# A change to a kernel

A Trainium2 kernel in raw Bass. Each change is traced through the code before it is run; then its result is given, and at the end why.

## The inputs

From the reference program:

~~~python
kernel_name = 'mk_decoder_preln_d1_seqx_r4_79a0c9'
~~~

The reference program's inputs, by name, type and shape:

~~~text
x: float32 [4, 512, 512]
itok_BxS_13_99985: int32 [4, 512]
ctx_2048: float32 [4, 512, 512]
L0_attn_w_gate: float32 [2816, 512]
L0_attn_g_gate: float32 [512]
L0_attn_w_down: float32 [512, 1408]
L0_attn_g_down: float32 [1408]
L0_ffn_gate_w: float32 [8, 512]
L0_ffn_w_gate: float32 [8, 512, 352]
L0_ffn_w_up: float32 [8, 512, 352]
L0_ffn_w_down: float32 [8, 352, 512]
L0_ffn_sw_gate: float32 [512, 704]
L0_ffn_sw_up: float32 [512, 704]
L0_ffn_sw_down: float32 [704, 512]
~~~

## The kernel

This version passes the check below. Parts that the changes do not touch are left out, as marked.

~~~python
from collections import namedtuple
from contextlib import ExitStack
import numpy as np
import concourse.bass as bass
import concourse.mybir as mybir
F32, F16, BF16 = mybir.dt.float32, mybir.dt.float16, mybir.dt.bfloat16
I32 = mybir.dt.int32
ALU = mybir.AluOpType
ACT = mybir.ActivationFunctionType
AX = mybir.AxisListType
P = 128
D = 512
KD = D // P
N = 2048
T = N // P
IA = 1408
KI = IA // P
CW = 352
HALVES = 2
CA = IA // CW
E_B, E_C = 4, 8
J_B = T + E_B - 1
J_C = 2 * T + E_C - 1
VOCAB = 25000
PER_EXPERT = VOCAB // E_B
# ... lines 26 to 28 left out
SHARES = IS // IC
SLOT = KD * 2 * IC + (ICP // P) * D
LOADS_PER_SLOT = 4
CHUNK = SLOT // LOADS_PER_SLOT
SLOTS = SHARES + E_C
# ... lines 34 to 37 left out
SCALE_B, SCALE_C = 256.0, 64.0
R0 = 20
R1 = R0 + J_C
TILES = SHARES * T + J_C
PAIRS = T // 2
S_ROUNDS = PAIRS
SELS = 8
Step = namedtuple("Step", "t u h first")
def pipeline(engine, count, stages, begin=None, end=None, kind=None):
    todo = [(g, stage, *(span[0] if span else (0, count))) for g, stage, *span in stages]
    begin = min(g + lo for g, _, lo, _ in todo) if begin is None else begin
    end = max(g + hi for g, _, _, hi in todo) if end is None else end
    k_lo, k_hi = kind or (0, count)
    first = max(begin, max(g + max(lo, k_lo) + 2 for g, _, lo, _ in todo))
    turns = max(0, (min(end, min(g + min(hi, k_hi) for g, _, _, hi in todo)) - first) // 2)
    def straight(rounds):
        for r in rounds:
            for g, stage, lo, hi in todo:
                if lo <= r - g < hi:
                    stage(Step(r - g, (r - g) % 2, (r - g) // 2, r - g))
    if turns == 0:
        straight(range(begin, end))
        return
    straight(range(begin, first))
    with engine.Fori(0, turns) as i:
        for c in range(2):
            for g, stage, _, _ in todo:
                t = first + c - g
                stage(Step(i * 2 + t, t % 2, i + t // 2, t))
    straight(range(first + 2 * turns, end))
# ... lines 68 to 81 left out
def of_pair(stage, i):
    return lambda s: stage(Step(s.t * 2 + i, i, s.t, s.first * 2 + i))
def before(engine, sem, t, back, per=1):
# ... lines 85 to 87 left out
def build(nc, x, tok, wgate, wdown, ggate, gdown, ctxt, gatew, wmoe, out):
    ctx = ExitStack()
    with ctx:
        def sb(name, shape, dt):
            return ctx.enter_context(nc.sbuf_tensor(name, shape, dt))
        def sem(name):
            return ctx.enter_context(nc.semaphore(name))
        def two(name):
            return [sem(f"{name}{i}") for i in range(2)]
# ... lines 97 to 100 left out
        yB_d = dram("yB_d", (J_B * P, D), F32)
        yC_d = dram("yC_d", (J_C * P, D), F32)
        x3_d = dram("x3_d", (N, D), F32)
        w_hi = sb("w_hi", [P, SLOTS * SLOT], F16)
        w_lo = sb("w_lo", [P, SLOTS * SLOT], F16)
        class Carver:
            def __init__(self, tensor, slot, slots):
                self.flat, self.at, self.end = tensor, slot * SLOT, (slot + slots) * SLOT
            def take(self, n, dt):
                words = n * (2 if dt == F32 else 1)
                view = self.flat[:, self.at:self.at + words]
                self.at += words
                assert self.at <= self.end
                return view if dt == F16 else view.bitcast(dt)
        stage_hi, stage_lo = Carver(w_hi, 0, 4), Carver(w_lo, 0, 4)
        OG = 2 * IA
# ... lines 117 to 119 left out
        wgT = [tern_hi.take(OG, BF16) for _ in range(3)] + [tern_lo.take(OG, BF16)]
        wdT = tern_lo.take(KI * D, BF16)
        a6h, a6l, a9h, a9l = Carver(w_hi, 6, 1), Carver(w_lo, 6, 1), Carver(w_hi, 9, 1), Carver(w_lo, 9, 1)
        xin = [a6h.take(D, F32) for _ in range(2)]
        xcen = [a6h.take(D, F32) for _ in range(2)]
        xq = [a6l.take(D, BF16) for _ in range(2)]
        xqT = [a6l.take(D, BF16) for _ in range(2)]
# ... lines 127 to 132 stand in the diff
        sil = [ah.take(CW, F32) for _ in range(2)]
        gd = ah.take(IA, F32)
        squares = ah.take(IA, BF16)
        qd = [al.take(IA, BF16) for _ in range(2)]
        qdT = [al.take(IA, BF16) for _ in range(2)]
        xres = [al.take(D, F32) for _ in range(2)]
# ... lines 139 to 147 left out
        yS = [s9l.take(D, F32) for _ in range(2)]
        rowsS = [s9l.take(2 * D, F16) for _ in range(2)]
        fh, fl = Carver(w_hi, SHARES, 2), Carver(w_lo, SHARES, 2)
        xF = [fh.take(D, F32) for _ in range(4)]
        yF = [[fl.take(D, F32) for _ in range(4)] for _ in range(2)]
        wstage = [sb(f"wstage{i}", [P, CHUNK], F32) for i in range(2)]
        rows = [sb(f"rows{i}", [P, 2 * D], F16) for i in range(2)]
        hT = [sb(f"hT{i}", [P, 2 * KD, P], F16) for i in range(2)]
# ... lines 156 to 165 stand in the diff
        asum = sb("asum", [P, KD + 2], F32)
        wmean = sb("wmean", [P, 2], F32)
        wm127 = sb("wm127", [P, 2], F32)
        winv = sb("winv", [P, 2], F32)
        tokI, tokF = sb("tokI", [P, T], I32), sb("tokF", [P, T], F32)
        gw32 = sb("gw32", [P, KD * E_C], F32)
# ... lines 172 to 182 left out
        cg = [sb(f"cg{i}", [P, 1], F32) for i in range(2)]
        stats1 = sb("stats1", [P, 6], F32)
        mv1 = sb("mv1", [P, 2], F32)
        var1 = sb("var1", [P, 1], F32)
# ... lines 187 to 206 stand in the diff
        idx = [sb(f"idx{i}", [P, 1], I32) for i in range(2)]
        idf = [[sb(f"idf{c}{i}", [P, 1], I32) for i in range(4)] for c in range(2)]
        logits = sb("logits", [P, T, E_C], F32)
        m12 = sb("m12", [P, 2, T], F32)
        wsum = sb("wsum", [P, T], F32)
        wtop = [sb(f"wtop{c}", [P, T], F32) for c in range(2)]
        banks = ctx.enter_context(nc.psum_tensor("banks", [P, 8, 512], F32))
        def bank(b, n=512, at=0):
            return banks[:, b, at:at + n]
# ... lines 216 to 235 left out
        xr_in, x1_out, hb_out = two("xr_in"), two("x1_out"), two("hb_out")
        x1_done, st1, mo1, rs1 = sem("x1_done"), sem("st1"), sem("mo1"), sem("rs1")
        smA_s, smG_s, smB_s = sem("smA_s"), sem("smG_s"), sem("smB_s")
        h_done, hi_done, lo_done = sem("h_done"), sem("hi_done"), sem("lo_done")
        ctx_in, ctx_hi, ctx_lo = two("ctx_in"), sem("ctx_hi"), sem("ctx_lo")
# ... lines 241 to 247 stand in the diff
        s_x, s_idx, s_y = two("s_x"), sem("s_idx"), two("s_y")
        s_x2, s_st, s_mo, s_rs, s_small = sem("s_x2"), sem("s_st"), sem("s_mo"), sem("s_rs"), sem("s_small")
        s_h, s_hi, s_lo, s_x2out, s_hout = sem("s_h"), sem("s_hi"), sem("s_lo"), two("s_x2out"), two("s_hout")
# ... lines 251 to 253 left out
        c_idx, c_shared, c_rows, c_T, c_ev = sem("c_idx"), two("c_shared"), two("c_rows"), sem("c_T"), sem("c_ev")
        c_gu, c_sil, c_p, c_pT = sem("c_gu"), sem("c_sil"), sem("c_p"), sem("c_pT")
        c_hi_s, c_lo_s, c_dn, c_yev, c_out = sem("c_phi"), sem("c_plo"), sem("c_dn"), sem("c_yev"), two("c_out")
        sh_x, sh_out = sem("sh_x"), sem("sh_out")
        f_idx, f_a, f_o = sem("f_idx"), sem("f_a"), sem("f_o")
        f_x, f_y, f_out = ([sem(f"{n}{i}") for i in range(4)] for n in ("f_x", "f_y", "f_out"))
        CTX = 2 * D
# ... lines 261 to 266 left out
        def alone(engine, name, s, value):
            engine.wait_ge(s, value)
            engine.sem_inc(passed[name], 1)
        def slot_9_free(engine):
            engine.wait_ge(s_lg, T)
            engine.wait_ge(s_hi, T)
            engine.wait_ge(s_lo, T)
            for u in range(2):
# ... lines 275 to 286 stand in the diff
            sp.dma_start(tokI[:], tok[:]).then_inc(tok_in, 16)
            sp.dma_start(gg, ggate.broadcast_to([P, D])).then_inc(gains_in, 16)
            sp.dma_start(gw32[:], gatew[:]).then_inc(gains_in, 16)
# ... lines 290 to 305 left out
            def load_ctx(s):
                before(sp, ctx_lo, s.t, 2)
                sp.dma_start(wstage[s.u][:, 0:CTX], ctxt[:, bass.ds(s.t * CTX, CTX)]).then_inc(ctx_in[s.u], 16)
# ... lines 309 to 318 left out
            sp.dma_start(gd, gdown.broadcast_to([P, IA])).then_inc(gd_in, 16)
            pipeline(sp, T, stages, begin=-2)
            def load_w(q, u, wait):
                if wait:
                    sp.wait_ge(wlo_done, q - 1)
                sp.dma_start(wstage[u][:], wmoe[bass.ds(q * P, P), :]).then_inc(w_in[u], 16)
            def b_load(s):
                if isinstance(s.t, int) and s.t < 2:
                    sp.wait_ge(ctx_lo, CTX_CHUNKS)
                load_w(s.t, s.u, not (isinstance(s.t, int) and s.t < 2))
# ... lines 329 to 336 stand in the diff
                sp.dma_start(xS[s.u], tiles(x1_d, s.t)).then_inc(s_x[s.u], 16)
            def s_storex2(s):
                sp.wait_ge(s_x2, s.t + 1)
# ... lines 340 to 349 left out
            def c_rows_in(s):
# ... lines 351 to 353 left out
                if isinstance(s.t, int) and tile == 1:
                    sp.wait_ge(b_T, J_B)
                sp.wait_ge(c_T, results_before(s))
                sp.dma_start(rows[s.u][:], tiles(hC_d, tile)).then_inc(c_shared[s.u], 16)
            def c_sum_in(s):
# ... lines 359 to 361 left out
                if isinstance(s.t, int) and s.t == 0:
                    sp.wait_ge(b_out[0], 16 * ((J_B + 1) // 2))
                if isinstance(s.t, int) and s.first == R1 + (R1 - J_C) % SHARES:
                    sp.wait_ge(c_out[0], 16 * ((J_C + 1) // 2))
                if not (isinstance(s.t, int) and s.t == 0):
                    alone(sp, "sp", sh_out, tile * 16)
                sp.dma_start(yrow[0][:], tiles(x2_d, tile)).then_inc(sh_x, 16)
            def c_store(s):
                if routed(s):
                    sp.wait_ge(c_yev, results_before(s) + 1)
                    sp.dma_start(tiles(yC_d, s.t - R0), yrow[s.u][:]).then_inc(c_out[s.u], 16)
# ... lines 373 to 381 left out
            w_rest = (0, W_REST)
            pipeline(sp, TILES, [(W_LAG - 1, s_loadw, w_rest), (-1, of_pair(s_stored, 0), pairs), (-1, of_pair(s_stored, 1), pairs),
# ... lines 384 to 388 left out
                     end=S_ROUNDS)
# ... lines 390 to 392 left out
            def f_load(s):
# ... lines 394 to 397 left out
                for i in range(2):
                    slot, t = odd * 2 + i, pair * 2 + i
# ... lines 400 to 402 left out
            def f_store(s):
                pair, odd, _ = output_pair(s)
# ... lines 405 to 412 left out
        def _(pool):
# ... lines 414 to 442 left out
            def gains(s, half):
                at = slice(half * IA // HALVES, (half + 1) * IA // HALVES)
# ... lines 445 to 450 left out
            def small_g(s):
# ... lines 452 to 457 left out
                pool.tensor_scalar(w[:, 0:1], ssq[s.u][:], 1.0 / IA, EPS_RMS, ALU.mult, ALU.add).then_inc(smG_s, 1)
# ... lines 459 to 461 left out
                pool.tensor_scalar(w[:, 2:3], gmax[s.u][:], w[:, 1:2], EPS_Q, ALU.mult, ALU.max).then_inc(smG_s, 1)
# ... lines 463 to 465 left out
            def h_lo(s):
# ... lines 467 to 469 left out
                pool.tensor_tensor(rows[s.u][:, D:2 * D], hA, rows[s.u][:, 0:D], ALU.subtract).then_inc(lo_done, 1)
            pipeline(pool, T, [(-2, small_x), (1, small_g), (3, small_b), (0, lambda s: gains(s, 0)),
                               (0, lambda s: gains(s, 1)), (3, h_lo)])
            def gather(s, order, done, index, inv, dst, table, t0=0):
                pool.tensor_copy(index[s.u][:], inv[:, bass.ds(s.t - t0, 1)]).then_inc(order, 1)
                alone(pool, "pool", order, s.t + (1 - t0))
                pool.indirect_dma_start(out=dst[s.u][:] if dst is rows else dst[s.u], out_offset=None, in_=table[:, :],
                                        in_offset=bass.IndirectOffsetOnAxis(ap=index[s.u][:], axis=0)).then_inc(done[s.u], 16)
            for u in range(2):
                pool.wait_ge(hb_out[u], 16 * HALF)
            pool.wait_ge(routeB, 1)
            def b_gather(s):
# ... lines 482 to 484 left out
                gather(s, b_idx, b_rows, idx, invB, rows, hB_d)
            pipeline(pool, J_B, [(-1, b_gather)])
            for u in range(2):
                pool.wait_ge(b_out[u], 16 * ((J_B + 1 - u) // 2))
                pool.wait_ge(b_rows[u], 16 * ((J_B + 1 - u) // 2))
            def s_gather(s):
# ... lines 491 to 502 stand in the diff
            pool.wait_ge(routeC, 1)
            def c_gather(s):
                alone(pool, "pool", c_T, results_before(s) - (0 if isinstance(s.t, int) and s.t == R0 else 1))
                if not (isinstance(s.t, int) and s.t < R0 + 2):
                    alone(pool, "pool", c_rows[s.u], (s.h - R0 // 2) * 16)
                gather(s, c_idx, c_rows, idx, invC, rows, hC_d, R0)
            pipeline(pool, TILES, [(-1, c_gather, (R0, R1))], kind=(R0, R1))
            for u in range(2):
                pool.wait_ge(c_out[u], 16 * ((J_C + 1 - u) // 2))
            def f_gather(s):
                pair, odd, turn = output_pair(s)
                for i in range(2):
                    slot, n = odd * 2 + i, pair * 2 + i
                    if not (isinstance(pair, int) and pair < 2):
# ... lines 517 to 523 stand in the diff
                                                in_offset=bass.IndirectOffsetOnAxis(ap=idf[c][slot][:], axis=0)).then_inc(f_y[slot], 16)
            pipeline(pool, TILES, [(1, f_gather, last)])
        @block.scalar
        def _(act):
# ... lines 528 to 533 left out
            act.activation(gw_hi[:], gw32[:], ACT.Copy, scale=SCALE_C).then_inc(gw_done, 1)
            def x_round(s):
# ... lines 536 to 538 left out
                act.activation(xmag[s.u], xcen[s.u], ACT.Copy, bias=MAGIC, scale=cx[s.u][:]).then_inc(x_mag, 1)
            def x_evac(s):
                act.wait_ge(x_T, s.t + 1)
                before(act, gu_done, s.t, 2, CA)
                act.copy(xqT[s.u], bank(4, 256).bitcast(BF16)).then_inc(x_ev, 1)
            def silu(s, c):
# ... lines 545 to 549 left out
                act.activation(sil[c % 2], bank(c % 2, CW), ACT.Silu, scale=dqx[s.u][:]).then_inc(sil_done, 1)
            def dequant_x(s):
# ... lines 552 to 555 left out
                act.activation(dqx[s.u][:], smA[s.u][:, 2:3], ACT.Copy, scale=wm127[:, 0:1]).then_inc(x_dq, 1)
# ... lines 557 to 560 left out
            def square(s):
# ... lines 562 to 577 left out
            def ctx_split(s):
                act.wait_ge(ctx_in[s.u], (s.h + 1) * 16)
                at = bass.ds(s.t * CTX, CTX)
                act.activation(c_hi[:, at], wstage[s.u][:, 0:CTX], ACT.Copy, scale=SCALE_B).then_inc(ctx_hi, 1)
            act.wait_ge(means_done, 1)
            for k in range(KD):
                act.activation(wg32[k], wg32[k], ACT.Copy, bias=MAGIC, scale=winv[:, 0:1]).then_inc(round_done, 1)
# ... lines 585 to 589 left out
            for half in range(2):
                at = slice(half * OG, (half + 1) * OG)
                act.activation(wdT[:, at], wd32[:, at], ACT.Abs, accum_out=asum[:, KD + half:KD + half + 1]).then_inc(abs_done, 1)
            pipeline(act, T, stages, begin=0, end=1)
            act.wait_ge(means_done, 2)
            for half in range(2):
                at = slice(half * OG, (half + 1) * OG)
                act.activation(wd32[:, at], wd32[:, at], ACT.Copy, bias=MAGIC, scale=winv[:, 1:2]).then_inc(round_done, 1)
            pipeline(act, T, stages, begin=1)
            def split_hi(s, first=0):
                act.wait_ge(w_in[s.u], (s.h + (first // 2 + 1)) * 16)
                act.activation(w_hi[:, bass.ds((s.t + first) * CHUNK, CHUNK)], wstage[s.u][:], ACT.Copy,
                               scale=SCALE_C).then_inc(whi_done, 1)
            def b_evac(s):
                act.wait_ge(b_T, s.t + 1)
                before(act, b_t, s.t, 2)
                act.copy(hT[s.u][:].rearrange("p a n -> p (a n)"), bank(0).bitcast(F16)).then_inc(b_ev, 1)
            def b_silu(s):
                act.wait_ge(b_t, s.t + 1)
                before(act, b_aT, s.t, 2)
                act.activation(bs[s.u], bank(1 + s.u), ACT.Silu, scale=1.0 / SCALE_B).then_inc(b_sil, 1)
            def b_split(s):
                act.wait_ge(b_aT, s.t + 1)
                before(act, b_y, s.t, 2)
                act.copy(bpT[s.u][:, 0, :], bank(3)).then_inc(b_hi, 1)
# ... lines 615 to 623 stand in the diff
                before(act, s_T, s.t, 2)
                if isinstance(s.t, int) and s.t == 2:
                    act.wait_ge(c_T, 1)
                act.copy(rowsS[s.u][:, 0:D], hS).then_inc(s_hi, 1)
            def s_evac(s):
                act.wait_ge(s_T, s.t + 1)
                before(act, s_lg, s.t, 1)
                act.copy(hTS.rearrange("p a n -> p (a n)"), bank(0).bitcast(F16)).then_inc(s_ev, 1)
            def s_w(s):
# ... lines 633 to 638 stand in the diff
                act.wait_ge(c_T, results_before(s) + 1)
                if not (isinstance(s.t, int) and s.t == 0):
                    two_ago = routed(s) and not (isinstance(s.t, int) and s.t == R0)
                    act.wait_ge(c_gu, s.t - 1 if two_ago else s.t)
                act.copy(hT[s.u][:].rearrange("p a n -> p (a n)"), bank(0).bitcast(F16)).then_inc(c_ev, 1)
            def c_silu(s):
                act.wait_ge(c_gu, s.t + 1)
                before(act, c_pT, s.t, 1)
                act.activation(cs[:, 0:IC], bank(1 + s.u, IC), ACT.Silu, scale=1.0 / SCALE_C).then_inc(c_sil, 1)
            def c_split(s):
                act.wait_ge(c_pT, s.t + 1)
                before(act, c_dn, s.t, 1)
                act.copy(cpT[:, 0, :], bank(5, ICP)).then_inc(c_hi_s, 1)
            act.wait_ge(b_y, J_B)
            w_rest = (0, W_REST)
# ... lines 654 to 656 left out
            beside_stages = [(0, c_silu), (-1, c_evac), (0, c_split), (W_LAG, s_w, w_rest)]
            pipeline(act, TILES, beside_stages, begin=S_ROUNDS, end=S_ROUNDS + 2)
            act.wait_ge(exp_done, 1)
            act.activation(rt[:], rt[:], ACT.Exp).then_inc(exp_done, 1)
            pipeline(act, TILES, beside_stages, begin=S_ROUNDS + 2, end=R0, kind=(0, R0))
            pipeline(act, TILES, [(0, c_silu), (-1, c_evac), (0, c_split)], begin=R0, kind=(R0, R1))
        @block.vector
        def _(dve):
            r = [0]
            def step(ins):
# ... lines 667 to 677 stand in the diff
                step(dve.tensor_copy(rank[:, :, 0:E], rank_sums.rearrange("p (t e) -> p t e", e=E)))
# ... lines 679 to 718 stand in the diff
            dve.tensor_copy(eyeH[:], eyeF[:]).then_inc(const_steps, 1)
# ... lines 720 to 734 stand in the diff
                dve.bn_stats(stats[s.u][:], xin[s.u]).then_inc(x_stats, 1)
            def x_moments(s):
                alone(dve, "dve", x_stats, s.t + 1)
                dve.bn_aggr(mv[s.u][:], stats[s.u][:]).then_inc(x_mom, 1)
            def x_center(s):
# ... lines 740 to 743 left out
                dve.scalar_tensor_tensor(out=xcen[s.u], in0=xin[s.u], scalar=mv[s.u][:, 0:1], in1=gg,
                                         op0=ALU.subtract, op1=ALU.mult).then_inc(x_cen, 1)
            def x_absmax(s):
                dve.wait_ge(x_cen, s.t + 1)
                dve.tensor_reduce(xmax[s.u][:], xcen[s.u], AX.X, ALU.max, apply_absolute_value=True).then_inc(x_max, 1)
# ... lines 749 to 752 left out
            def x_factor(s):
                dve.wait_ge(x_rec, s.t + 1)
                dve.tensor_scalar(cx[s.u][:], cx[s.u][:], smA[s.u][:, 1:2], 127.0, ALU.mult, ALU.mult).then_inc(x_small, 1)
# ... lines 756 to 759 left out
            def g_factor(s):
                dve.wait_ge(g_rec, s.t + 1)
                dve.tensor_scalar(cg[s.u][:], cg[s.u][:], smG[s.u][:, 1:2], 127.0, ALU.mult, ALU.mult).then_inc(g_small, 1)
            def x_int(s):
                dve.wait_ge(x_mag, s.t + 1)
                before(dve, x_T, s.t, 2)
                dve.tensor_scalar(xq[s.u], xmag[s.u], MAGIC, 127.0, ALU.subtract, ALU.min).then_inc(x_q, 1)
# ... lines 767 to 804 left out
            def ctx_rest(s):
                dve.wait_ge(ctx_hi, s.t + 1)
                at = bass.ds(s.t * CTX, CTX)
# ... lines 808 to 815 left out
            dve.scalar_tensor_tensor(out=gw_lo[:], in0=gw32[:], scalar=SCALE_C, in1=gw_hi[:],
                                     op0=ALU.mult, op1=ALU.subtract).then_inc(gw_done, 1)
# ... lines 818 to 823 left out
            def ternary(dst, rounded, n):
                dve.wait_ge(round_done, n + 1)
                dve.tensor_scalar(dst, rounded, MAGIC, 1.0, ALU.subtract, ALU.min).then_inc(clip_done, 1)
# ... lines 827 to 833 left out
            for half in range(2):
                at = slice(half * OG, (half + 1) * OG)
                ternary(wdT[:, at], wd32[:, at], KD + half)
            pipeline(dve, T, stages, begin=1)
            def split_lo(s, first=0):
                at = bass.ds((s.t + first) * CHUNK, CHUNK)
                dve.wait_ge(whi_done, s.t + (first + 1))
                dve.scalar_tensor_tensor(out=w_lo[:, at], in0=wstage[s.u][:], scalar=SCALE_C, in1=w_hi[:, at],
                                         op0=ALU.mult, op1=ALU.subtract).then_inc(wlo_done, 1)
            def b_prod(s):
                dve.wait_ge(b_sil, s.t + 1)
                dve.tensor_tensor(bs[s.u], bank(1 + s.u), bs[s.u], ALU.mult).then_inc(b_a, 1)
            def b_rest(s):
                dve.wait_ge(b_hi, s.t + 1)
                dve.tensor_tensor(bpT[s.u][:, 1, :], bank(3), bpT[s.u][:, 0, :], ALU.subtract).then_inc(b_lo, 1)
            def b_rows_out(s):
# ... lines 850 to 858 stand in the diff
                dve.scalar_tensor_tensor(out=xS[s.u], in0=yS[s.u], scalar=1.0 / SCALE_B ** 2, in1=xS[s.u],
                                         op0=ALU.mult, op1=ALU.add).then_inc(s_x2, 1)
                dve.wait_ge(s_x2, s.t + 1)
                before(dve, s_rs, s.t, 1)
                dve.bn_stats(stats1[:], xS[s.u]).then_inc(s_st, 1)
                alone(dve, "dve", s_st, s.t + 1)
# ... lines 865 to 867 left out
            def norm2(s):
# ... lines 869 to 871 left out
                dve.tensor_scalar(hS, xS[s.u], mv1[:, 0:1], rstd1[:], ALU.subtract, ALU.mult).then_inc(s_h, 1)
            def s_rest(s):
                dve.wait_ge(s_hi, s.t + 1)
                dve.tensor_tensor(rowsS[s.u][:, D:2 * D], hS, rowsS[s.u][:, 0:D], ALU.subtract).then_inc(s_lo, 1)
            def keep_logits(s):
# ... lines 877 to 886 stand in the diff
            def c_rest(s):
                dve.wait_ge(c_hi_s, s.t + 1)
                dve.tensor_tensor(cpT[:, 1, :], bank(5, ICP), cpT[:, 0, :], ALU.subtract).then_inc(c_lo_s, 1)
            def c_rows_out(s):
                if not routed(s):
                    tile, half = shared_part(s)
                    if half == SHARES - 1:
                        dve.wait_ge(c_dn, s.t + 1)
                        dve.wait_ge(sh_x, (tile + 1) * 16)
                        dve.scalar_tensor_tensor(out=yrow[0][:], in0=bank(6), scalar=1.0 / SCALE_C ** 2, in1=yrow[0][:],
                                                 op0=ALU.mult, op1=ALU.add).then_inc(c_yev, 1)
                    return
                dve.wait_ge(c_dn, s.t + 1)
                if isinstance(s.t, int) and s.t == R0:
                    dve.wait_ge(sh_out, R0 // SHARES * 16)
                    dve.wait_ge(b_out[1], 16 * (J_B // 2))
                if not (isinstance(s.t, int) and s.t < R0 + 2):
                    dve.wait_ge(c_out[s.u], (s.h - R0 // 2) * 16)
# ... lines 905 to 950 stand in the diff
                pair, odd, turn = output_pair(s)
                slot, n = odd * 2 + i, pair * 2 + i
                terms = ((yF[0][slot], wtop[0][:, bass.ds(n, 1)], f_a), (yF[1][slot], wtop[1][:, bass.ds(n, 1)], f_o))
                dve.wait_ge(f_x[slot], (turn + 1) * 16)
                dve.wait_ge(f_y[slot], (turn + 1) * 32)
                for k, (term, factor, done) in enumerate(terms):
                    if k > 0:
                        dve.wait_ge(f_a, n + 1)
                    dve.scalar_tensor_tensor(out=xF[slot], in0=term, scalar=factor, in1=xF[slot],
                                             op0=ALU.mult, op1=ALU.add).then_inc(done, 1)
            pipeline(dve, TILES, [(0, c_prod), (2, lambda s: f_sum(s, 0), last), (0, c_rest), (1, c_rows_out),
                                  (2, lambda s: f_sum(s, 1), last)], begin=R1 + 2)
        @block.tensor
        def _(pe):
# ... lines 965 to 976 stand in the diff
            route_sums(E_B, 0, 6)
            route_inverse(bank(7, J_B), J_B, range(T), T, 0)
            pe.wait_ge(abs_done, KD)
            pe.wait_ge(routeB, 1)
            pe.matmul(bank(7, KD, 128), onesF[:], asum[:, 0:KD], start=True, stop=True).then_inc(tot_done, 1)
# ... lines 982 to 987 left out
            def gate_up(s, c):
# ... lines 989 to 994 left out
                for half in range(2):
                    at = half * IA + c * CW
# ... lines 997 to 1091 left out
            def c_gate_up(s):
# ... lines 1093 to 1095 left out
                slot = slot_of(s)
# ... lines 1097 to 1106 left out
            def c_down(s):
# ... lines 1108 to 1112 left out
                slot = slot_of(s)
# ... lines 1114 to 1118 left out
            pe.wait_ge(wlo_done, SHARES * LOADS_PER_SLOT)
            pe.wait_ge(b_yev, J_B)
            pe.wait_ge(pad_done, 1)
            pipeline(pe, TILES, [(0, c_gate_up), (0, of_pair(s_router, 1), pairs), (-1, lambda s: s_turn(s, 0), pairs), (1, c_down),
                                 (-1, of_pair(s_router, 0), pairs), (-1, c_turn), (0, c_turn_p),
                                 (-1, lambda s: s_turn(s, 1), pairs)], end=S_ROUNDS)
            pipeline(pe, TILES, c_stages, begin=S_ROUNDS, end=S_ROUNDS + 3)
            pe.wait_ge(s_lgev, T)
            route_sums(E_C, 2, 7)
            pipeline(pe, TILES, c_stages, begin=S_ROUNDS + 3, end=S_ROUNDS + 4)
# ... lines 1129 to 1135 stand in the diff
            pipeline(pe, TILES, c_stages, begin=R0, kind=(R0, R1))
def layouts(x, tok, w_gate, g_gate, w_down, g_down, ctx, gate_w, we_gate, we_up, we_down, sw_gate, sw_up, sw_down):
    def steps(w):
        return w.reshape(-1, P, w.shape[1]).transpose(1, 0, 2)
    def padded(w, rows):
        return np.concatenate([w, np.zeros((rows - w.shape[0], w.shape[1]), w.dtype)])
    def slot(gate, up, down):
# ... lines 1143 to 1145 left out
    slots = [slot(sw_gate[:, a], sw_up[:, a], sw_down[a]) for a in parts]
# ... lines 1147 to 1172 left out
~~~

## The check

Each version is built for the chip and then run in the instruction-level simulator with its race detector on. The run must end, and the outputs must be finite and agree with the reference within bounds. A version can fail by a data race, a semaphore race, a deadlock, NaN or inf, wrong values, a read of memory that it has not written, or a refusal by the build. The simulator fills memory that was never written with NaN and refuses most reads of bytes that still belong to an earlier tile.

## Change 1, to the kernel above

~~~diff
--- before.py
+++ after.py
@@ -127,6 +127,7 @@
         xmag = [a6l.take(D, F32) for _ in range(2)]
         gg = a9h.take(D, F32)
         hA = a9l.take(D, F32)
+        eyeB, onesF, iotaI = a9l.take(P, BF16), a9l.take(P, F32), a9l.take(P, F32).bitcast(I32)
         ah, al = Carver(w_hi, 0, 4), Carver(w_lo, 0, 4)
         sw = [ah.take(IA, F32) for _ in range(2)]
         swg = [ah.take(IA, F32) for _ in range(2)]
@@ -156,10 +157,8 @@
         yrow = [sb(f"yrow{i}", [P, D], F32) for i in range(2)]
         cs = sb("cs", [P, ICP], F32)
         cpT = sb("cpT", [P, 2, ICP], F16)
-        eyeF, eyeH, eyeB = sb("eyeF", [P, P], F32), sb("eyeH", [P, P], F16), sb("eyeB", [P, P], BF16)
-        onesF = sb("onesF", [P, P], F32)
+        eyeF, eyeH = sb("eyeF", [P, P], F32), sb("eyeH", [P, P], F16)
         onesH, triH = sb("onesH", [P, P], F16), sb("triH", [P, P], F16)
-        iotaI = sb("iotaI", [P, P], I32)
         iotaF = sb("iotaF", [P, P], F32)
         tokidI, tokid = sb("tokidI", [P, T], I32), sb("tokid", [P, T], F32)
         powh = sb("powh", [P, 1], F32)
@@ -187,20 +186,21 @@
         rstd1 = sb("rstd1", [P, 1], F32)
         W2 = T * E_C
         oh = sb("oh", [P, T, E_C], F16)
-        oh12 = [sb(f"oh{c}_", [P, T, E_C], F32) for c in range(2)]
-        ohsum = sb("ohsum", [P, T + 1, E_C], F16)
+        oh12 = sb("oh12", [P, 2, T, E_C], F32)
+        zeroH = sb("zeroH", [P, 1, E_C], F16)
         rank = sb("rank", [P, T + 1, E_C], F32)
         rt = sb("rt", [P, T, E_C], F32)
-        rt2 = sb("rt2", [P, T, E_C], F32)
+        rt2 = sb("rt2", [P, 2, T, E_C], F32)
+        upto = sb("upto", [P, E_C, E_C], F32)
+        cmpJ = sb("cmpJ", [P, J_C * E_C], F32)
         eI = sb("eI", [P, E_C], I32)
         eF = sb("eF", [P, 3, E_C], F32)
-        rI = sb("rI", [P, 2, T], I32)
-        rF = sb("rF", [P, 4, T], F32)
-        posF = sb("posF", [P, T], F32)
-        posB = sb("posB", [P, T], I32)
-        posC = [sb(f"posC{c}", [P, T], I32) for c in range(2)]
-        selR = [sb(f"selR{i}", [P, P], F16) for i in range(SELS)]
-        selJ = [sb(f"selJ{i}", [P, J_C], F16) for i in range(SELS)]
+        rI = sb("rI", [P, 2, 2, T], I32)
+        rF = sb("rF", [P, 4, 2, T], F32)
+        posF = sb("posF", [P, 2, T], F32)
+        posB, posC = sb("posB", [P, 1, T], I32), sb("posC", [P, 2, T], I32)
+        selR = sb("selR", [P, SELS, P], F16)
+        selJ = sb("selJ", [P, SELS * J_C], F16)
         jF = sb("jF", [P, J_C], F32)
         invB, invC = sb("invB", [P, J_B], I32), sb("invC", [P, J_C], I32)
         expB, expC = sb("expB", [P, J_B], I32), sb("expC", [P, J_C], I32)
@@ -241,7 +241,7 @@
         route = sem("route")
         route_mm, sel_done, inv_mm = sem("route_mm"), sem("sel_done"), sem("inv_mm")
         routeB, routeC = sem("routeB"), sem("routeC")
-        w_in, whi_done, wlo_done = two("w_in"), sem("whi_done"), sem("wlo_done")
+        w_in, whi_done, w_scaled, wlo_done = two("w_in"), sem("whi_done"), sem("w_scaled"), sem("wlo_done")
         b_idx, b_rows, b_T, b_ev = sem("b_idx"), two("b_rows"), sem("b_T"), sem("b_ev")
         b_t, b_sil, b_a, b_aT = sem("b_t"), sem("b_sil"), sem("b_a"), sem("b_aT")
         b_hi, b_lo, b_y, b_yev, b_out = sem("b_hi"), sem("b_lo"), sem("b_y"), sem("b_yev"), two("b_out")
@@ -275,12 +275,12 @@
                 engine.wait_ge(s_hout[u], 16 * HALF)
                 engine.wait_ge(s_x2out[u], 16 * HALF)
         last = (TILES - PAIRS, TILES)
-        W_B = (SLOTS - 3) * LOADS_PER_SLOT
+        W_B = J_B // 2 * 2
         W_REST = CHUNKS - W_B
         W_FREE = W_REST - LOADS_PER_SLOT
-        W_LAG = S_ROUNDS - 2
+        W_LAG = -2
         pairs = (0, PAIRS)
-        assert W_B <= 2 * J_B and W_LAG + W_REST <= R0
+        assert W_LAG + W_FREE >= S_ROUNDS and W_LAG + W_REST <= R0
         block = ctx.enter_context(nc.Block())
         @block.sync
         def _(sp):
@@ -329,8 +329,7 @@
             def b_store(s):
                 sp.wait_ge(b_yev, s.t + 1)
                 sp.dma_start(tiles(yB_d, s.t), yrow[s.u][:]).then_inc(b_out[s.u], 16)
-            w_pairs = (0, W_B // 2)
-            pipeline(sp, J_B, [(1, b_store), (-1, of_pair(b_load, 0), w_pairs), (-1, of_pair(b_load, 1), w_pairs)])
+            pipeline(sp, J_B, [(-1, b_load, (0, W_B)), (1, b_store)])
             def s_load(s):
                 before(sp, s_x2out[s.u], s.h, 1, 16)
                 before(sp, s_h, s.t, 2)
@@ -491,12 +490,19 @@
                 if not (isinstance(s.t, int) and s.t < 2):
                     alone(pool, "pool", s_x2, s.t - 1)
                     alone(pool, "pool", s_y[s.u], s.h * 16)
-                gather(s, s_idx, s_y, idx, posB, yS, yB_d)
+                gather(s, s_idx, s_y, idx, posB[:, 0], yS, yB_d)
             def s_rstd(s):
                 alone(pool, "pool", s_mo, s.t + 1)
                 rsqrt_chain(s_small, s.t, mv1[:, 1:2], EPS_LN, var1[:], rstd1[:], s_rs)
-            pipeline(pool, PAIRS, [(-2, of_pair(s_rstd, 0)), (-3, of_pair(s_gather, 0)), (-2, of_pair(s_rstd, 1)),
-                                   (-3, of_pair(s_gather, 1))])
+            def s_w(s):
+                if isinstance(s.t, int) and s.t == W_FREE:
+                    slot_9_free(pool)
+                alone(pool, "pool", w_scaled, s.t + 1)
+                at = bass.ds((s.t + W_B) * CHUNK, CHUNK)
+                pool.tensor_tensor(w_lo[:, at], wstage[s.u][:], w_hi[:, at], ALU.subtract).then_inc(wlo_done, 1)
+            pipeline(pool, R0, [(-2, of_pair(s_rstd, 0), pairs), (-3, of_pair(s_gather, 0), pairs), (-2, of_pair(s_rstd, 1), pairs),
+                                (-3, of_pair(s_gather, 1), pairs), (W_LAG, s_w, (0, W_REST))], end=S_ROUNDS)
+            pipeline(pool, R0, [(W_LAG, s_w, (0, W_REST))], begin=S_ROUNDS)
             for u in range(2):
                 pool.wait_ge(s_hout[u], 16 * HALF)
                 pool.wait_ge(s_y[u], 16 * HALF)
@@ -517,7 +523,7 @@
                         alone(pool, "pool", f_o, n - 3)
                         alone(pool, "pool", f_y[slot], turn * 32)
                     for c in range(2):
-                        pool.tensor_copy(idf[c][slot][:], posC[c][:, bass.ds(n, 1)]).then_inc(f_idx, 1)
+                        pool.tensor_copy(idf[c][slot][:], posC[:, c, bass.ds(n, 1)]).then_inc(f_idx, 1)
                     alone(pool, "pool", f_idx, n * 2 + 2)
                     for c in range(2):
                         pool.indirect_dma_start(out=yF[c][slot], out_offset=None, in_=yC_d[:, :],
@@ -615,9 +621,7 @@
             act.wait_ge(z_done, T)
             act.wait_ge(x1_out[0], 16 * HALF)
             act.wait_ge(x1_out[1], 16 * HALF)
-            w_pairs = (0, W_B // 2)
-            pipeline(act, J_B, [(-1, b_evac), (0, of_pair(split_hi, 0), w_pairs), (0, b_silu), (0, b_split),
-                                (0, of_pair(split_hi, 1), w_pairs)])
+            pipeline(act, J_B, [(-1, b_evac), (0, b_silu), (0, b_split), (0, split_hi, (0, W_B))])
             def s_split(s):
                 act.wait_ge(s_h, s.t + 1)
                 before(act, s_hout[s.u], s.h, 1, 16)
@@ -633,6 +637,8 @@
                 if isinstance(s.t, int) and s.t == W_FREE:
                     slot_9_free(act)
                 split_hi(s, W_B)
+                act.wait_ge(whi_done, s.t + (W_B + 1))
+                act.activation(wstage[s.u][:], wstage[s.u][:], ACT.Copy, scale=SCALE_C).then_inc(w_scaled, 1)
             def c_evac(s):
                 if rows_slot(s) != s.u:
                     return
@@ -667,11 +673,8 @@
                 r[0] += 1
                 ins.then_inc(route, 1)
                 dve.wait_ge(route, r[0])
-            def routing(experts, tiles_, chosen, inv, experts_of, pos, done, rank_sums, inv_sums, n_mm, n_inv, n_sel, beside):
-                E = experts
-                step(dve.memset(ohsum[:, 0, 0:E], 0.0))
-                for t in range(T):
-                    step(dve.tensor_tensor(ohsum[:, t + 1, 0:E], ohsum[:, t, 0:E], oh[:, t, 0:E], ALU.add))
+            def routing(experts, tiles_, choices, inv, experts_of, pos, done, rank_sums, inv_sums, n_mm, n_inv, n_sel, beside):
+                E, C = experts, choices
                 dve.sem_inc(route_mm, 1)
                 beside()
                 dve.wait_ge(route_mm, n_mm + 2)
@@ -679,40 +682,48 @@
                 step(dve.tensor_scalar(eI[:, 0:E], rank[:, T, 0:E], float(P - 1), None, ALU.add))
                 step(dve.tensor_scalar(eI[:, 0:E], eI[:, 0:E], 7, None, ALU.logical_shift_right))
                 step(dve.tensor_copy(eF[:, 0, 0:E], eI[:, 0:E]))
-                step(dve.tensor_copy(eF[:, 1, 0:E], eF[:, 0, 0:E]))
-                for e in range(1, E):
-                    step(dve.tensor_tensor(eF[:, 1, e:e + 1], eF[:, 1, e:e + 1], eF[:, 1, e - 1:e], ALU.add))
+                square = cmpJ[:, 0:E * E].rearrange("p (a e) -> p a e", e=E)
+                step(dve.tensor_tensor(square, upto[:, 0:E, 0:E], eF[:, 0:1, 0:E].broadcast_to([P, E, E]), ALU.mult))
+                step(dve.tensor_reduce(eF[:, 1, 0:E], square, AX.X, ALU.add))
                 step(dve.tensor_tensor(eF[:, 2, 0:E], eF[:, 1, 0:E], eF[:, 0, 0:E], ALU.subtract))
-                step(dve.tensor_scalar(jF[:, 0:tiles_], iotaF[:, 0:tiles_], eF[:, 1, 0:1], None, ALU.is_ge))
-                for e in range(1, E):
-                    step(dve.scalar_tensor_tensor(out=jF[:, 0:tiles_], in0=iotaF[:, 0:tiles_], scalar=eF[:, 1, e:e + 1],
-                                                  in1=jF[:, 0:tiles_], op0=ALU.is_ge, op1=ALU.add))
+                ended = cmpJ[:, 0:tiles_ * E].rearrange("p (j e) -> p j e", e=E)
+                each_j = iotaF[:, 0:tiles_].rearrange("p (j a) -> p j a", a=1).broadcast_to([P, tiles_, E])
+                step(dve.tensor_tensor(ended, each_j, eF[:, 1:2, 0:E].broadcast_to([P, tiles_, E]), ALU.is_ge))
+                step(dve.tensor_reduce(jF[:, 0:tiles_], ended, AX.X, ALU.add))
                 step(dve.tensor_scalar(experts_of[:], jF[:, 0:tiles_], float(E - 1), None, ALU.min))
                 beside()
-                for c, one in enumerate(chosen):
-                    step(dve.tensor_tensor(rt2[:, :, 0:E], one[:, :, 0:E], rank[:, 0:T, 0:E], ALU.mult))
-                    step(dve.tensor_reduce(rF[:, 0, :], rt2[:, :, 0:E], AX.X, ALU.add))
-                    step(dve.tensor_tensor(rt2[:, :, 0:E], one[:, :, 0:E], eF[:, 2:3, 0:E].broadcast_to([P, T, E]), ALU.mult))
-                    step(dve.tensor_reduce(rF[:, 1, :], rt2[:, :, 0:E], AX.X, ALU.add))
-                    step(dve.tensor_copy(rI[:, 0, :], rF[:, 0, :]))
-                    step(dve.tensor_scalar(rI[:, 1, :], rI[:, 0, :], 7, None, ALU.logical_shift_right))
-                    step(dve.tensor_copy(rF[:, 2, :], rI[:, 1, :]))
-                    step(dve.scalar_tensor_tensor(out=rF[:, 3, :], in0=rF[:, 2, :], scalar=-float(P), in1=rF[:, 0, :],
-                                                  op0=ALU.mult, op1=ALU.add))
-                    step(dve.tensor_tensor(rF[:, 2, :], rF[:, 2, :], rF[:, 1, :], ALU.add))
-                    step(dve.scalar_tensor_tensor(out=posF[:], in0=rF[:, 2, :], scalar=float(P), in1=rF[:, 3, :],
-                                                  op0=ALU.mult, op1=ALU.add))
-                    step(dve.tensor_copy(pos[c][:], posF[:]))
-                    for t in range(T):
-                        n = c * T + t
-                        if n >= SELS:
-                            dve.wait_ge(inv_mm, n_inv + n - SELS + 1)
-                        dve.tensor_scalar(selR[n % SELS][:], iotaF[:], rF[:, 3, t:t + 1], None, ALU.is_equal).then_inc(sel_done, 1)
-                        dve.tensor_scalar(selJ[n % SELS][:, 0:tiles_], iotaF[:, 0:tiles_], rF[:, 2, t:t + 1], tokid[:, t:t + 1],
-                                          ALU.is_equal, ALU.mult).then_inc(sel_done, 1)
-                        if t % SELS == SELS - 1:
-                            beside()
-                dve.wait_ge(inv_mm, n_inv + len(chosen) * T)
+                rank_t, first_t, tile_t, slot_t = (rF[:, i, 0:C, :] for i in range(4))
+                for c in range(C):
+                    step(dve.tensor_tensor(rt2[:, c, :, 0:E], oh12[:, c, :, 0:E], rank[:, 0:T, 0:E], ALU.mult))
+                step(dve.tensor_reduce(rank_t, rt2[:, 0:C, :, 0:E], AX.X, ALU.add))
+                for c in range(C):
+                    step(dve.tensor_tensor(rt2[:, c, :, 0:E], oh12[:, c, :, 0:E], eF[:, 2:3, 0:E].broadcast_to([P, T, E]), ALU.mult))
+                step(dve.tensor_reduce(first_t, rt2[:, 0:C, :, 0:E], AX.X, ALU.add))
+                step(dve.tensor_copy(rI[:, 0, 0:C, :], rank_t))
+                step(dve.tensor_scalar(rI[:, 1, 0:C, :], rI[:, 0, 0:C, :], 7, None, ALU.logical_shift_right))
+                step(dve.tensor_copy(tile_t, rI[:, 1, 0:C, :]))
+                def flat(ap):
+                    return ap.rearrange("p c t -> p (c t)")
+                step(dve.scalar_tensor_tensor(out=flat(slot_t), in0=flat(tile_t), scalar=-float(P), in1=flat(rank_t),
+                                              op0=ALU.mult, op1=ALU.add))
+                step(dve.tensor_tensor(tile_t, tile_t, first_t, ALU.add))
+                step(dve.scalar_tensor_tensor(out=flat(posF[:, 0:C, :]), in0=flat(tile_t), scalar=float(P), in1=flat(slot_t),
+                                              op0=ALU.mult, op1=ALU.add))
+                step(dve.tensor_copy(pos[:], posF[:, 0:C, :]))
+                sel_j = selJ[:, 0:SELS * tiles_].rearrange("p (n j) -> p n j", j=tiles_)
+                def each(ap, n):
+                    return ap.rearrange("p (n a) -> p n a", a=1).broadcast_to([P, SELS, n])
+                for g in range(C * T // SELS):
+                    c, at = g * SELS // T, slice(g * SELS % T, g * SELS % T + SELS)
+                    if g > 0:
+                        dve.wait_ge(inv_mm, n_inv + g * SELS)
+                    slots = iotaF[:].rearrange("p (a s) -> p a s", a=1).broadcast_to([P, SELS, P])
+                    dve.tensor_tensor(selR[:], slots, each(rF[:, 3, c, at], P), ALU.is_equal).then_inc(sel_done, 1)
+                    all_j = iotaF[:, 0:tiles_].rearrange("p (a j) -> p a j", a=1).broadcast_to([P, SELS, tiles_])
+                    step(dve.tensor_tensor(sel_j, all_j, each(rF[:, 2, c, at], tiles_), ALU.is_equal))
+                    dve.tensor_tensor(sel_j, sel_j, each(tokid[:, at], tiles_), ALU.mult).then_inc(sel_done, 1)
+                    beside()
+                dve.wait_ge(inv_mm, n_inv + C * T)
                 step(dve.tensor_copy(inv[:], inv_sums))
                 dve.sem_inc(done, 1)
             dve.wait_ge(consts, CONSTS)
@@ -720,15 +731,18 @@
             dve.tensor_copy(eyeB[:], eyeF[:]).then_inc(const_steps, 1)
             step(dve.tensor_copy(iotaF[:], iotaI[:]))
             step(dve.tensor_copy(tokid[:], tokidI[:]))
+            step(dve.memset(zeroH[:], 0.0))
+            step(dve.tensor_tensor(upto[:], iotaF[:, 0:E_C].rearrange("p (e a) -> p e a", a=1).broadcast_to([P, E_C, E_C]),
+                                   iotaF[:, 0:E_C].rearrange("p (a e) -> p a e", a=1).broadcast_to([P, E_C, E_C]), ALU.is_ge))
             dve.wait_ge(tok_in, 16)
             step(dve.tensor_copy(tokF[:], tokI[:]))
-            step(dve.memset(oh12[0][:, :, 0:1], 1.0))
+            step(dve.memset(oh12[:, 0, :, 0:1], 1.0))
             for e in range(1, E_B):
-                step(dve.tensor_scalar(oh12[0][:, :, e], tokF[:], float(e * PER_EXPERT), None, ALU.is_ge))
+                step(dve.tensor_scalar(oh12[:, 0, :, e], tokF[:], float(e * PER_EXPERT), None, ALU.is_ge))
             for e in range(E_B - 1):
-                step(dve.tensor_tensor(oh12[0][:, :, e], oh12[0][:, :, e], oh12[0][:, :, e + 1], ALU.subtract))
-            step(dve.tensor_copy(oh[:, :, 0:E_B], oh12[0][:, :, 0:E_B]))
-            routing(E_B, J_B, oh12[:1], invB, expB, [posB], routeB, bank(6, (T + 1) * E_B), bank(7, J_B), 0, 0, 0, lambda: None)
+                step(dve.tensor_tensor(oh12[:, 0, :, e], oh12[:, 0, :, e], oh12[:, 0, :, e + 1], ALU.subtract))
+            step(dve.tensor_copy(oh[:, :, 0:E_B], oh12[:, 0, :, 0:E_B]))
+            routing(E_B, J_B, 1, invB, expB, posB, routeB, bank(6, (T + 1) * E_B), bank(7, J_B), 0, 0, 0, lambda: None)
             def x_spread(s):
                 dve.wait_ge(x_in[s.u], (s.h + 1) * 16)
                 before(dve, x_small, s.t, 2)
@@ -850,9 +864,7 @@
                 dve.wait_ge(b_y, s.t + 1)
                 before(dve, b_out[s.u], s.h, 1, 16)
                 dve.tensor_copy(yrow[s.u][:], bank(4 + s.u)).then_inc(b_yev, 1)
-            w_pairs = (0, W_B // 2)
-            pipeline(dve, J_B, [(0, of_pair(split_lo, 0), w_pairs), (0, b_prod), (0, b_rest), (1, b_rows_out),
-                                (0, of_pair(split_lo, 1), w_pairs)])
+            pipeline(dve, J_B, [(0, b_prod), (0, b_rest), (1, b_rows_out), (0, split_lo, (0, W_B))])
             def residual2(s):
                 dve.wait_ge(s_x[s.u], (s.h + 1) * 16)
                 dve.wait_ge(s_y[s.u], (s.h + 1) * 16)
@@ -877,10 +889,6 @@
                 dve.wait_ge(s_lg, s.t + 1)
                 dve.tensor_scalar(logits[:, bass.ds(s.t, 1), :].rearrange("p a e -> p (a e)"), bank(7, E_C),
                                   1.0 / SCALE_C, None, ALU.mult).then_inc(s_lgev, 1)
-            def s_w(s):
-                if isinstance(s.t, int) and s.t == W_FREE:
-                    slot_9_free(dve)
-                split_lo(s, W_B)
             def c_prod(s):
                 dve.wait_ge(c_sil, s.t + 1)
                 dve.tensor_tensor(cs[:, 0:IC], bank(3 + s.u, IC), cs[:, 0:IC], ALU.mult).then_inc(c_p, 1)
@@ -905,46 +913,44 @@
                 dve.tensor_copy(yrow[s.u][:], bank(6)).then_inc(c_yev, 1)
             dve.wait_ge(b_y, J_B)
             dve.memset(cs[:, IC:ICP], 0.0).then_inc(pad_done, 1)
-            w_rest = (0, W_REST)
-            beside_stages = [(0, c_prod), (0, c_rest), (1, c_rows_out), (W_LAG, s_w, w_rest)]
+            beside_stages = [(0, c_prod), (0, c_rest), (1, c_rows_out)]
             pipeline(dve, TILES, [(-2, of_pair(residual2, 0), pairs), (0, c_prod), (0, of_pair(keep_logits, 1), pairs),
                                   (-2, of_pair(norm2, 0), pairs), (-2, of_pair(residual2, 1), pairs),
                                   (-2, of_pair(s_rest, 0), pairs), (-1, of_pair(keep_logits, 0), pairs), (0, c_rest),
-                                  (-2, of_pair(norm2, 1), pairs), (1, c_rows_out), (-2, of_pair(s_rest, 1), pairs),
-                                  (W_LAG, s_w, w_rest)], end=S_ROUNDS)
+                                  (-2, of_pair(norm2, 1), pairs), (1, c_rows_out), (-2, of_pair(s_rest, 1), pairs)], end=S_ROUNDS)
             rounds_beside = iter(range(S_ROUNDS, TILES))
             def beside():
                 r = next(rounds_beside)
                 pipeline(dve, TILES, beside_stages, begin=r, end=r + 1)
             dve.wait_ge(s_lgev, T)
-            step(dve.tensor_copy(rt2[:], logits[:]))
+            step(dve.tensor_copy(rt2[:, 0], logits[:]))
             iota_e = iotaF[:, 0:E_C].rearrange("p (a e) -> p a e", a=1).broadcast_to([P, T, E_C])
             def over_e(ap):
                 return ap.rearrange("p (t a) -> p t a", a=1).broadcast_to([P, T, E_C])
             for c in range(2):
-                step(dve.tensor_reduce(m12[:, c, :], rt2[:], AX.X, ALU.max))
-                step(dve.tensor_tensor(oh12[c][:], rt2[:], over_e(m12[:, c, :]), ALU.not_equal))
-                step(dve.tensor_scalar(oh12[c][:], oh12[c][:], 64.0, None, ALU.mult))
-                step(dve.tensor_tensor(oh12[c][:], oh12[c][:], iota_e, ALU.add))
-                step(dve.tensor_reduce(wsum[:], oh12[c][:], AX.X, ALU.min))
-                step(dve.tensor_tensor(oh12[c][:], iota_e, over_e(wsum[:]), ALU.is_equal))
+                step(dve.tensor_reduce(m12[:, c, :], rt2[:, 0], AX.X, ALU.max))
+                step(dve.tensor_tensor(oh12[:, c], rt2[:, 0], over_e(m12[:, c, :]), ALU.not_equal))
+                step(dve.tensor_scalar(oh12[:, c], oh12[:, c], 64.0, None, ALU.mult))
+                step(dve.tensor_tensor(oh12[:, c], oh12[:, c], iota_e, ALU.add))
+                step(dve.tensor_reduce(wsum[:], oh12[:, c], AX.X, ALU.min))
+                step(dve.tensor_tensor(oh12[:, c], iota_e, over_e(wsum[:]), ALU.is_equal))
                 if c == 0:
                     beside()
-                    step(dve.tensor_scalar(rt[:], oh12[c][:], -3.0e38, None, ALU.mult))
-                    step(dve.tensor_tensor(rt2[:], rt2[:], rt[:], ALU.add))
+                    step(dve.tensor_scalar(rt[:], oh12[:, c], -3.0e38, None, ALU.mult))
+                    step(dve.tensor_tensor(rt2[:, 0], rt2[:, 0], rt[:], ALU.add))
             step(dve.tensor_tensor(rt[:], logits[:], over_e(m12[:, 0, :]), ALU.subtract))
             dve.sem_inc(exp_done, 1)
-            step(dve.tensor_tensor(oh[:], oh12[0][:], oh12[1][:], ALU.add))
+            step(dve.tensor_tensor(oh[:], oh12[:, 0], oh12[:, 1], ALU.add))
             beside()
-            routing(E_C, J_C, oh12, invC, expC, posC, routeC, bank(7, (T + 1) * E_C), bank(7, J_C, 256), 2, T, 2 * T, beside)
+            routing(E_C, J_C, 2, invC, expC, posC, routeC, bank(7, (T + 1) * E_C), bank(7, J_C, 256), 2, T, 2 * T // SELS, beside)
             dve.wait_ge(exp_done, 2)
             step(dve.tensor_reduce(wsum[:], rt[:], AX.X, ALU.add))
             step(dve.reciprocal(wsum[:], wsum[:]))
             step(dve.tensor_scalar(wsum[:], wsum[:], 1.0 / SCALE_C ** 2, None, ALU.mult))
             for c in range(2):
-                step(dve.tensor_tensor(rt2[:], oh12[c][:], rt[:], ALU.mult))
-                step(dve.tensor_reduce(posF[:], rt2[:], AX.X, ALU.add))
-                step(dve.tensor_tensor(wtop[c][:], posF[:], wsum[:], ALU.mult))
+                step(dve.tensor_tensor(rt2[:, 0], oh12[:, c], rt[:], ALU.mult))
+                step(dve.tensor_reduce(posF[:, 0], rt2[:, 0], AX.X, ALU.add))
+                step(dve.tensor_tensor(wtop[c][:], posF[:, 0], wsum[:], ALU.mult))
             pipeline(dve, TILES, beside_stages, begin=next(rounds_beside), end=R0, kind=(0, R0))
             pipeline(dve, TILES, [(0, c_prod), (0, c_rest), (1, c_rows_out)], begin=R0, end=R1 + 2, kind=(R0, R1))
             def f_sum(s, i):
@@ -965,12 +971,15 @@
             def route_sums(experts, n_mm, b):
                 E = experts
                 pe.wait_ge(route_mm, n_mm + 1)
-                pe.matmul(bank(b, (T + 1) * E), onesH[:], ohsum[:, :, 0:E], start=True, stop=False)
+                pe.matmul(bank(b, (T + 1) * E), onesH[:], zeroH[:, :, 0:E].broadcast_to([P, T + 1, E]), start=True, stop=False)
+                for t in range(T):
+                    pe.matmul(bank(b, (T - t) * E, (t + 1) * E), onesH[:], oh[:, t:t + 1, 0:E].broadcast_to([P, T - t, E]),
+                              start=False, stop=False)
                 pe.matmul(bank(b, T * E), triH[:], oh[:, :, 0:E], start=False, stop=True).then_inc(route_mm, 1)
             def route_inverse(to, tiles_, numbers, count, n_sel):
                 for n in numbers:
-                    pe.wait_ge(sel_done, n_sel + 2 * n + 2)
-                    pe.matmul(to, selR[n % SELS][:], selJ[n % SELS][:, 0:tiles_],
+                    pe.wait_ge(sel_done, n_sel + 2 * (n // SELS + 1))
+                    pe.matmul(to, selR[:, n % SELS], selJ[:, n % SELS * tiles_:(n % SELS + 1) * tiles_],
                               start=(n == 0), stop=(n == count - 1)).then_inc(inv_mm, 1)
             pe.wait_ge(consts, CONSTS)
             pe.wait_ge(const_steps, 5)
@@ -1129,7 +1138,7 @@
             groups = S_ROUNDS + 4
             for r in range(groups, groups + 2 * T // SELS):
                 pipeline(pe, TILES, c_stages, begin=r, end=r + 1)
-                route_inverse(bank(7, J_C, 256), J_C, range((r - groups) * SELS, (r - groups + 1) * SELS), 2 * T, 2 * T)
+                route_inverse(bank(7, J_C, 256), J_C, range((r - groups) * SELS, (r - groups + 1) * SELS), 2 * T, 2 * T // SELS)
             pipeline(pe, TILES, c_stages, begin=groups + 2 * T // SELS, end=R0, kind=(0, R0))
             pe.wait_ge(routeC, 1)
             pe.wait_ge(wlo_done, CHUNKS)
~~~

### Trace

1. The hunks in order.
- Carver `a9l` gains `eyeB` (128 words), `onesF` (256) and `iotaI` (256) in w_lo slot 9; their own tensors go.
- Routing scratch: `oh12`, `rt2`, `rI`, `rF`, `posF`, `posC`, `selR`, `selJ` are merged or widened; `zeroH`, `upto`, `cmpJ` are new; `ohsum` goes.
- Semaphore `w_scaled` is new.
- W_B, W_LAG and the assert change.
- SP, Act and DVE: the B phase handles one weight chunk per round.
- Pool: new `s_w` writes `w_lo`, and `gather` takes `posB[:, 0]`.
- Act `s_w` adds an in-place scale of `wstage`; DVE `s_w` goes.
- DVE routing is batched. PE `route_sums` accumulates the prefix in PSUM, and `route_inverse` counts groups of SELS.

2. Constants. T=16, J_B=19, J_C=39, R0=20, PAIRS=S_ROUNDS=8. The share-count lines are left out; slot 9 exists and SLOTS = SHARES + 8, and SHARES=2 (SLOTS=10, CHUNKS=40) fits the old assert: W_B=28, W_REST=12, 6+12=18<=20. The new values are W_B=18, W_REST=22, W_FREE=18, W_LAG=-2. The assert gives 16>=8 and 20<=20, so it holds. W_B is even, so chunk parity still agrees with `s.u`.

3. B phase. `b_load(t)` runs at SP round t-1 and waits `wlo_done >= t-1`, so chunk t-2 has left `wstage[t%2]`. SP round r loads r+1, which needs DVE round r-1, then stores r-1, which needs DVE round r. DVE round r needs the load from SP round r-1. Every edge points to an earlier round or an earlier line. Trips t=0,1 wait on ctx_lo; the last chunk is 17.

4. Does the handover of `wlo_done` from DVE to Pool make a wait ambiguous? DVE supplies 1..18. Pool's first increment follows `pool.wait_ge(b_out[u], ...)`, whose last stores follow `b_yev` of DVE round 19, behind `split_lo(17)` on DVE. The skill calls the VectorE queue strict FIFO. Pool then supplies 19..40, and PE's wait for CHUNKS gets 18+22=40.

5. New `s_w` data path. Act waits `w_in`, writes w_hi, waits `whi_done >= t+19`, scales `wstage` in place and increments `w_scaled`. Pool waits `w_scaled >= t+1`, then subtracts w_hi and increments `wlo_done`. SP reloads that buffer only after `wlo_done >= q-1` through `load_w`. Scaling by 64 is exact, so w_lo is the old value. All operands are SBUF, legal for Pool.

6. Round order of `s_w`. Act round r handles t=r+2, loaded at SP round r-1, which needs Pool `s_w(r)` at Pool round r-2. That round needs DVE round r-2 (`s_mo`, `s_x2`). Pool puts `s_w` last, after the rstd and gather stages that DVE needs. Act rounds 8 and 9 run before its `exp_done` wait; DVE raises `exp_done` after round 8, which needs Act round 8. No cycle appears in the printed stages; the SP and Act lists are partly left out.

7. Chunks 18..27 used to be written in the B phase and are now written in S. Are slots 4 to 6 free then? The old code put weights there even earlier. Slots 7 and 8 start at t=10, round 8, after B ended (`b_y`, `b_out`); the old code wrote slot 7 from round 6.

8. Is `slot_9_free(pool)` really called at t=18? In `pipeline(pool, R0, ..., begin=S_ROUNDS)`, first=8 and the upper bound is -2+min(22,20)=18, so turns=5 and t=10..19 are loop values. `isinstance(s.t, int)` is false at 18, so the call is skipped. Act also skips it: its loop covers rounds 10..17, t=12..19.

9. What orders the write to w_lo slot 9 then? The contents are yS and rowsS. Pool at t=18 follows Act's scale at Act round 16, after Act's wait on `exp_done`. `exp_done` follows `dve.wait_ge(s_lgev, T)`, hence all router matmuls, transposes, splits and residual reads. What remains is the last stores from rowsS. Act's chunk 36 also waits `w_in`, issued by SP at round 15, after the `s_stored` stages of all pairs (rounds -1..6). The body of `s_stored` is left out. The old Act loop (t=4..11, with W_FREE=8) skipped its call for w_hi slot 9 as well, which suggests that SP supplies an order for x2 stores but does not prove it for the rowsS stores. This stays the weakest point; no printed line shows a race.

10. The carved constants. `a9l` needs 1024+128+256+256=1664 words of a slot that also takes yS and rowsS (4096), so it fits. eyeB and onesF are read by PE in phase A. Later users of slot 9 start behind PE's B or S results, after those matmuls. iotaI is consumed by `step(dve.tensor_copy(iotaF[:], iotaI[:]))` at the start. Users of slot 9 in left-out lines cannot be checked.

11. `route_sums`. The zero matmul starts bank b over 17·E columns (136 for E=8). For t=0 it adds `oh[0]` to columns E..17E; for t=15 it adds to the last E only. The triangle matmul adds to the first 16·E. Column T holds the total. The zero matmul's start clears the bank's bits and sets them on all the columns used, so the rest accumulate. zeroH is written under `step` before `route_mm`.

12. Batched ranks. `upto[i,j]` is i>=j, so the reduce gives inclusive ends. `ended` uses 39·8=312 columns, the size of cmpJ. `rank_t` to `slot_t` are contiguous [P,C,T], so `flat` merges. The reduce of rt2 [P,C,T,E] has three free dimensions, within the 4-D layout. Each dependent instruction is stepped.

13. Selectors. Group g writes selR and selJ with two `sel_done` increments. PE waits `n_sel + 2*(n//8+1)`: 2 for n=0..7, 4 for n=8..15. C starts at n_sel = 4, matching B's two groups, and ends at 12. Reuse waits `inv_mm >= n_inv + g*8`, all reads of the prior group. Token numbers up to 2047 are exact in fp16.

14. Can `beside` deadlock with PE? DVE calls it for rounds 8, 9, 10, 11, then 12..15 after each group. PE runs rounds 12..15, each followed by a group. DVE group 1 waits for PE group 0, which needs DVE round 12, already issued. The next DVE pipeline begins at 16.

15. Space. Growth in named tensors: +512+256+1248+128+256+64, against -1280-256, about +0.9 KiB per partition. The whole sum cannot be formed from the printed lines.

16. Weighing. No printed line leads to a failure. The riskiest access is Pool's w_lo slot 9 write with its guard skipped in the loop; it is closed for readers by `exp_done` and `w_scaled`, and for stores only through SP's order ahead of `w_in`, partly unseen. The forecast is a pass, with a data race there as the main alternative.

Verdict before the run: it passes the check (chance of passing: 70 in 100).

### Result

The version deadlocked.

~~~text
DeadlockException: Deadlock detected!
simulate(): machine quiescent with 22 timeline(s) still parked — deadlock:
  Core 0: ACT waits for PE, PE waits for PL, PL waits for ACT.
  The program has branches, so an instruction said to be still to come may never run.
  Core 0: ACT is stuck at I-3123 (EventSemaphore, just before kernel.py:649): c_T (Sem223) is 10 and must be >= 11. PE I-8132 (Matmult, kernel.py:1033) would add 1, but com
~~~

## Trying a fix

The message shows Act just before line 649, the copy of `c_evac`, with c_T at 10 and 11 needed. Ten shared tiles precede R0=20, so this is `c_evac(20)` in Act round 19. Its count comes from PE's transpose of the first routed tile, whose rows Pool gathers. The PE text is cut; that its stuck Matmult is this transpose, waiting on c_rows, is likely. Pool reaches `c_gather` only after `s_w(21)` at its round 19, which waits w_scaled >= 22. Act raises that in `s_w(21)`, also round 19, but `beside_stages` puts `c_evac` first. W_LAG=-2 with W_REST=22 brought `s_w` into round 19, and moving the subtraction to Pool closed the cycle; step 6 compared other rounds. Act must scale the last chunk before waiting for gathered rows. Placing `s_w` first in Act's list does so and keeps the split of work. DVE's list has no `s_w` left, and PE and Pool print no such order.

~~~diff
--- before.py
+++ after.py
@@ -661,5 +661,5 @@
                                   (0, c_split), (-1, of_pair(s_evac, 1), pairs), (-2, of_pair(s_split, 1), pairs),
                                   (W_LAG, s_w, w_rest)], end=S_ROUNDS)
-            beside_stages = [(0, c_silu), (-1, c_evac), (0, c_split), (W_LAG, s_w, w_rest)]
+            beside_stages = [(W_LAG, s_w, w_rest), (0, c_silu), (-1, c_evac), (0, c_split)]
             pipeline(act, TILES, beside_stages, begin=S_ROUNDS, end=S_ROUNDS + 2)
             act.wait_ge(exp_done, 1)
~~~

Act round 19 now scales chunk 39 before `c_evac(20)`, so Pool can finish, see routeC and gather. At round r, `s_w` needs SP's load from round r-1, which needs Pool's chunk from round r-2, so the earlier place should close no new cycle; SP's later stage list is unseen. Stages, counts and space stay the same. The main remaining risk is a hidden second fault, above all the slot 9 guard that Pool's loop skips, or wrong values from the batched routing. Chance of passing: 80 in 100.

The patched version passed the check.

The pass confirms the ring and the reorder as a cure; the patched version was not run on a chip. "Act must scale the last chunk before waiting for gathered rows" is too strong: Pool could issue `c_gather` for t=20 before its own last `s_w` instead. The new order holds in Act rounds 8 to 19 though only round 19 needs it, so `c_silu`, `c_evac` and `c_split` each queue behind that round's weight chunk. The try inferred PE's wait on `c_rows`, whose lines are left out; the message says only that PE waits for Pool.

## Why change 1 failed

The rule comes from the code: each engine meets its waits in program order, so no increment that Pool needs may stand behind an Act wait that only Pool's later work can release. Before the change Pool had no `s_w`, so no wait for the last weight chunk stood ahead of `c_gather` in its queue, and Act's last chunk came in round 17, ahead of `c_evac(20)`.

A chip would hang too, because the Trainium skill's page on debugging hangs lists an unsatisfiable set of semaphore waits as a cause. Not run there.

The trace in hindsight. Step 6 went wrong. It ends with "No cycle appears in the printed stages" after tracing the early rounds and the `exp_done` handover; it never ran the last trip, round 19. It checked that Pool's `s_w` comes after the rstd and gather stages DVE needs, but not what Pool issues after `s_w`. Step 2 is true as far as it goes: the assert gives 20<=20 and holds, but it only keeps the last `s_w` within round 19, beside `c_evac` of t=20. Step 16 repeats the error of step 6 with "No printed line leads to a failure", and names a data race as the main alternative where the run deadlocked.

The order of the stages in `beside_stages` and the placement of `c_gather` below both Pool pipelines were printed, and step 2 had W_REST=22. They show Act's wait and Pool's wait; PE's link, the transpose that needs the gathered rows, lies in left-out lines and had to be inferred.

The skipped `slot_9_free` of steps 8 and 9 remains in the patched version: t=18 still falls in round 16, inside Pool's loop (rounds 8..17) and Act's (10..17). The check raised nothing there.

To carry over. When work moves to another engine's queue, run the last trip too. List what that queue issues afterwards, and check that no increment the queue still waits for sits behind a wait which needs that later work.
